# First full version of a two-layer graph network kernel (masked attention layer, degree-normalised aggregation layer, both with residual layer norm) in raw Bass with hand-placed semaphores on five engines

A Trainium2 kernel in raw Bass, reviewed for correctness before it was run.

## The reference

~~~python
import numpy as np
import jax
import jax.numpy as jnp
def _softmax(x, axis=-1):
    return jax.nn.softmax(x, axis=axis)
def _gelu(x):
    return jax.nn.gelu(x, approximate=True)
def _silu(x):
    return jax.nn.silu(x)
def _sigmoid(x):
    return jax.nn.sigmoid(x)
def _layernorm(x, axis=-1, eps=1e-05):
    m = jnp.mean(x, axis=axis, keepdims=True)
    v = jnp.var(x, axis=axis, keepdims=True)
    return (x - m) / jnp.sqrt(v + eps)
def _scatter_add(tgt, idx, src, axis=0):
    return tgt.at[idx].add(src)
def _segment_sum(src, seg, n):
    return jax.ops.segment_sum(src, seg, n)
kernel_name = 'mk_adj_resnorm_d2_adj_r2_8524ec'
def setup_inputs(seed: int=0):
    np.random.seed(seed)
    _w = jnp.asarray
    def _rec_inputs():
        import jax
        import jax.numpy as jnp
        _gk = jax.random.key(seed)
        x = -0.0002928 + 1 * jax.random.normal(jax.random.fold_in(_gk, 1), (4096, 256), jnp.float32)
        _a = jax.random.bernoulli(jax.random.fold_in(_gk, 2), 0.00390625, (4096, 4096))
        _a = jnp.logical_or(_a, jnp.swapaxes(_a, -1, -2))
        _a = jnp.logical_or(_a, jnp.eye(4096, dtype=bool))
        _af = _a.astype(jnp.float32)
        adj = _af
        return (x, adj)
    x, adj = _rec_inputs()
    def _L0_gnn_setup():
        import jax, jax.numpy as jnp
        import numpy as np
        N = 4096
        D_IN = 256
        D_OUT = 256
        NEG_BIG = -9000000000000000.0
        key = jax.random.key(seed)
        kx, ka, kw, kb, kn, ke = jax.random.split(key, 6)
        x = jax.random.normal(kx, (N, D_IN), dtype=jnp.float32)
        adj = (jax.random.uniform(ka, (N, N)) > 0.9).astype(jnp.float32)
        stdv = 1.0 / np.sqrt(D_OUT)
        weight = jax.random.uniform(kw, (D_IN, D_OUT), minval=-stdv, maxval=stdv, dtype=jnp.float32)
        bias = jax.random.uniform(kb, (D_OUT,), minval=-stdv, maxval=stdv, dtype=jnp.float32)
        node_w = jax.random.uniform(kn, (D_IN, 1), minval=-1.0, maxval=1.0, dtype=jnp.float32)
        stdv_e = 1.0 / np.sqrt(D_IN)
        edge_w = jax.random.uniform(ke, (D_IN, D_IN), minval=-stdv_e, maxval=stdv_e, dtype=jnp.float32)
        return {'x': x, 'adj': adj, 'weight': weight, 'bias': bias, 'node_w': node_w, 'edge_w': edge_w}
    _L0_gnn_all = _L0_gnn_setup()
    _L0_gnn_in = {k: v for k, v in _L0_gnn_all.items() if k in ('weight', 'bias', 'node_w', 'edge_w')}
    del _L0_gnn_all
    def _L1_gnn_setup():
        import jax, jax.numpy as jnp
        import numpy as np
        N, NIN, NOUT = (4096, 256, 256)
        key = jax.random.key(seed)
        k1, k2, k3 = jax.random.split(key, 3)
        H = jax.random.normal(k1, (N, NIN), dtype=jnp.float32)
        adj_matrix = jax.random.uniform(k2, (N, N), dtype=jnp.float32)
        W = jax.random.normal(k3, (NOUT, NIN), dtype=jnp.float32) / np.sqrt(NIN)
        b = jnp.zeros((NOUT,), dtype=jnp.float32)
        return {'H': H, 'adj_matrix': adj_matrix, 'W': W, 'b': b}
    _L1_gnn_all = _L1_gnn_setup()
    _L1_gnn_in = {k: v for k, v in _L1_gnn_all.items() if k in ('W', 'b')}
    del _L1_gnn_all
    return {'x': x, 'adj': adj, 'L0_gnn_weight': _L0_gnn_in['weight'], 'L0_gnn_bias': _L0_gnn_in['bias'], 'L0_gnn_node_w': _L0_gnn_in['node_w'], 'L0_gnn_edge_w': _L0_gnn_in['edge_w'], 'L1_gnn_W': _L1_gnn_in['W'], 'L1_gnn_b': _L1_gnn_in['b']}
def reference(x, adj, L0_gnn_weight, L0_gnn_bias, L0_gnn_node_w, L0_gnn_edge_w, L1_gnn_W, L1_gnn_b):
    import jax
    import jax.numpy as jnp
    def _L0_gnn_ref(x, adj, weight, bias, node_w, edge_w):
        import jax, jax.numpy as jnp
        import numpy as np
        N = 4096
        D_IN = 256
        D_OUT = 256
        NEG_BIG = -9000000000000000.0
        node_att = jax.nn.softmax(x @ node_w, axis=0)
        h = x @ edge_w
        e = h @ h.T
        e = jnp.where(adj > 0, e, NEG_BIG)
        edge_att = jax.nn.softmax(e, axis=1)
        combined_att = node_att * edge_att
        support = x @ weight
        output = adj * combined_att @ support
        return output + bias
    def _L1_gnn_ref(H, adj_matrix, W, b):
        import jax, jax.numpy as jnp
        import numpy as np
        N, NIN, NOUT = (4096, 256, 256)
        n = adj_matrix.shape[0]
        A = adj_matrix + jnp.eye(n, dtype=adj_matrix.dtype)
        deg = jnp.sum(A, axis=0)
        d = deg ** (-0.5)
        d = jnp.where(jnp.isinf(d), 0.0, d)
        A = d[:, None] * A * d[None, :]
        Hm = A @ H
        out = jnp.tanh(Hm @ W.T + b)
        return out
    x = _layernorm(x + _L0_gnn_ref(x, adj, L0_gnn_weight, L0_gnn_bias, L0_gnn_node_w, L0_gnn_edge_w), axis=-1)
    x = _layernorm(x + _L1_gnn_ref(x, adj, L1_gnn_W, L1_gnn_b), axis=-1)
    return x
_drawn_inputs = setup_inputs
def setup_inputs(seed=0):
    import zlib
    import numpy as np
    out = dict(_drawn_inputs(seed))
    spreads = {'L1_gnn_b': (0.0, 0.1)}
    factors = {'L0_gnn_weight': 108.49, 'L0_gnn_node_w': 62.425}
    for name, (base, spread) in spreads.items():
        noise = np.random.default_rng([zlib.crc32(name.encode()), seed]).standard_normal(out[name].shape)
        drawn = base * np.exp(spread * noise) if base else spread * noise
        out[name] = jnp.asarray(drawn.astype(out[name].dtype))
    for name, factor in factors.items():
        out[name] = (out[name] * factor).astype(out[name].dtype)
    return out
~~~

## The kernel

A first version; none has passed the check yet.

The kernel computes both layers in one launch and keeps `hT`, the support matrix and the layer-one result resident in SBUF while rows of `adj` stream through two buffers. PE transposes and projects `x`, then pipelines scores, transposes and value products. DVE masks, takes row maxima and normalises; ACT does the exponentials and PSUM copies; Pool stages query blocks and sums columns for the degrees. Layer two reuses the transpose and product pipeline with `dinv`-scaled rows, then applies the linear map, tanh and layer norm. Every cross-engine dependency is carried by a counted semaphore, and dependent DVE instructions are chained through `dve_chain`.

~~~python
from contextlib import ExitStack
import concourse.bass as bass
from concourse import mybir
P = 128
ALU = mybir.AluOpType
ACT = mybir.ActivationFunctionType
AX = mybir.AxisListType
F32 = mybir.dt.float32
I32 = mybir.dt.int32
RMAX = bass.bass_isa.ReduceOp.max
RADD = bass.bass_isa.ReduceOp.add
NEG_BIG = -9000000000000000.0
EPS = 1e-5
RSQRT_SEED = 0x5F3759DF
RSQRT_STEPS = 3
def general_path(nc, x, adj, w0, b0, node_w, edge_w, w1, b1, out):
    N, D = x.shape
    NB = N // P
    KD = D // P
    CH = 512
    UN = 1024
    U = N // UN
    C = N // CH
    TJ = CH // P
    GR = CH // P
    NG = NB // GR
    with ExitStack() as ctx:
        def sb(name, shape, dt=F32):
            return ctx.enter_context(nc.sbuf_tensor(name, shape, dt))
        def psum(name, shape, dt=F32):
            return ctx.enter_context(nc.psum_tensor(name, shape, dt))
        def sem(name):
            return ctx.enter_context(nc.semaphore(name))
        hT = sb("hT", [P, KD, N])
        sup = sb("sup", [P, NB, D])
        x1 = sb("x1", [P, NB, D])
        A = sb("A", [P, 2, N])
        M = sb("M", [P, 2, N])
        colsum = sb("colsum", [P, N])
        negs = sb("negs", [P, 2, CH])
        PT = sb("PT", [P, 4, CH])
        hI = sb("hI", [P, 2, KD, P])
        edge_sb = sb("edge_sb", [P, KD, D])
        w0n = sb("w0n", [P, KD, D + 1])
        w1T = sb("w1T", [P, KD, D])
        b0_sb = sb("b0_sb", [P, D])
        b1_sb = sb("b1_sb", [P, D])
        ident = sb("ident", [P, P])
        ones = sb("ones", [P, P])
        logits = sb("logits", [P, NB])
        att = sb("att", [P, NB])
        small = sb("small", [P, 8])
        unitmax = sb("unitmax", [P, U])
        negmax = sb("negmax", [P, 2])
        unitsum = sb("unitsum", [P, 2, U])
        rowscale = sb("rowscale", [P, 4])
        stats = sb("stats", [P, 6])
        meanvar = sb("meanvar", [P, 2])
        nv = sb("nv", [P, NB])
        ny = sb("ny", [P, NB])
        nt = sb("nt", [P, NB])
        dinv = sb("dinv", [P, NB])
        y = sb("y", [P, D])
        hm = sb("hm", [P, D])
        hmT = sb("hmT", [P, KD, P])
        th = sb("th", [P, D])
        obuf = sb("obuf", [P, 2, D])
        w1_sb = obuf
        b0_row, b1_row = y[0:1, :], hm[0:1, :]
        xg = [A[:, b, 0:GR * D].rearrange("p (r d) -> p r d", r=GR) for b in range(2)]
        xT = [M[:, b, 0:KD * CH].rearrange("p (k n) -> p k n", k=KD) for b in range(2)]
        E = [psum(f"E{i}", [P, UN]) for i in range(2)]
        T = [psum(f"T{i}", [P, CH]) for i in range(2)]
        O = [psum(f"O{i}", [P, CH]) for i in range(2)]
        S4 = T + O
        w_loaded = sem("w_loaded")
        x1_loaded = sem("x1_loaded")
        xg_loaded = sem("xg_loaded")
        a_loaded = [sem(f"a_loaded{i}") for i in range(2)]
        ident_zero = sem("ident_zero")
        consts = sem("consts")
        bias_ready = sem("bias_ready")
        bias_copied = sem("bias_copied")
        wt_ready = sem("wt_ready")
        wt_copied = sem("wt_copied")
        xt_ready = sem("xt_ready")
        xt_copied_act = sem("xt_copied_act")
        xt_copied_dve = sem("xt_copied_dve")
        h_ready = sem("h_ready")
        h_copied = sem("h_copied")
        sup_ready = sem("sup_ready")
        sup_copied = sem("sup_copied")
        node_dve = sem("node_dve")
        node_pool = sem("node_pool")
        node_act = sem("node_act")
        att_ready = sem("att_ready")
        hi_staged = sem("hi_staged")
        x_biased = sem("x_biased")
        a_summed = sem("a_summed")
        a_used = sem("a_used")
        e_ready = sem("e_ready")
        e_masked = sem("e_masked")
        negmax_ready = sem("negmax_ready")
        exp_done = sem("exp_done")
        p_ready = sem("p_ready")
        t_ready = sem("t_ready")
        t_copied = sem("t_copied")
        pv_done = sem("pv_done")
        o_read = sem("o_read")
        deg_ready = sem("deg_ready")
        g_ready = sem("g_ready")
        hm_ready = sem("hm_ready")
        hmt_ready = sem("hmt_ready")
        hmt_copied = sem("hmt_copied")
        lin_ready = sem("lin_ready")
        lin_biased = sem("lin_biased")
        tanh_done = sem("tanh_done")
        y_ready = sem("y_ready")
        stored = sem("stored")
        dve_chain = sem("dve_chain")
        x_groups = x.rearrange("(g r p) d -> g p r d", p=P, r=GR)
        x_rows = x.rearrange("(b p) d -> p b d", p=P)
        adj_rows = adj.rearrange("(b p) n -> b p n", p=P)
        out_rows = out.rearrange("(b p) d -> b p d", p=P)
        block = ctx.enter_context(nc.Block())
        @block.sync
        def _(sp):
            sp.dma_start(edge_sb[:, :, :], edge_w.rearrange("(k p) d -> p k d", p=P)).then_inc(w_loaded, 16)
            sp.dma_start(w0n[:, :, 0:D], w0.rearrange("(k p) d -> p k d", p=P)).then_inc(w_loaded, 16)
            sp.dma_start(w0n[:, :, D:D + 1], node_w.rearrange("(k p) d -> p k d", p=P),
                         allow_slow_non_contiguous=True).then_inc(w_loaded, 16)
            sp.dma_start(w1_sb[:, :, :], w1.rearrange("(k p) d -> p k d", p=P)).then_inc(w_loaded, 16)
            sp.dma_start(b0_row[:, :], b0.rearrange("(a d) -> a d", a=1)).then_inc(w_loaded, 16)
            sp.dma_start(b1_row[:, :], b1.rearrange("(a d) -> a d", a=1)).then_inc(w_loaded, 16)
            for g in range(2):
                sp.dma_start(xg[g], x_groups[g]).then_inc(xg_loaded, 16)
            with sp.Fori(2, NG - 1, 2) as g0:
                for b in range(2):
                    g = g0 + b
                    sp.wait_ge(xt_ready, g - 1)
                    sp.dma_start(xg[b], x_groups[bass.ds(g, 1)].rearrange("a p r d -> (a p) r d")
                                 ).then_inc(xg_loaded, 16)
            sp.dma_start(x1[:, :, :], x_rows).then_inc(x1_loaded, 16)
            sp.wait_ge(xt_ready, NG)
            for b in range(2):
                sp.dma_start(A[:, b, :], adj_rows[b]).then_inc(a_loaded[b], 16)
            with sp.Fori(2, NB - 1, 2) as i0:
                for b in range(2):
                    i = i0 + b
                    sp.wait_ge(a_used, i - 1)
                    sp.wait_ge(a_summed, i - 1)
                    sp.dma_start(A[:, b, :], adj_rows[bass.ds(i, 1)].rearrange("a p n -> (a p) n")
                                 ).then_inc(a_loaded[b], 16)
            for b in range(2):
                sp.wait_ge(a_used, NB - 1 + b)
                sp.wait_ge(a_summed, NB - 1 + b)
                sp.dma_start(A[:, b, :], adj_rows[b]).then_inc(a_loaded[b], 16)
            with sp.Fori(0, NB - 3, 2) as j0:
                for b in range(2):
                    j = j0 + b
                    sp.wait_ge(t_ready, C * (NB + 1) + C * j)
                    sp.dma_start(A[:, b, :], adj_rows[bass.ds(j + 2, 1)].rearrange("a p n -> (a p) n")
                                 ).then_inc(a_loaded[b], 16)
                    sp.wait_ge(y_ready, j + 1)
                    sp.dma_start(out_rows[bass.ds(j, 1)].rearrange("a p d -> (a p) d"), obuf[:, b, :]
                                 ).then_inc(stored, 16)
            for b in range(2):
                sp.wait_ge(y_ready, NB - 1 + b)
                sp.dma_start(out_rows[NB - 2 + b], obuf[:, b, :]).then_inc(stored, 16)
            sp.wait_ge(stored, 16 * NB)
        @block.tensor
        def _(pe):
            pe.wait_ge(consts, 3)
            pe.wait_ge(w_loaded, 96)
            nc.tensor.matmul(O[0][:, 0:D], ones[0:1, :], b0_row[:, :], start=True, stop=True)
            nc.tensor.matmul(O[1][:, 0:D], ones[0:1, :], b1_row[:, :], start=True, stop=True
                             ).then_inc(bias_ready, 1)
            for k in range(KD):
                for o in range(KD):
                    last = nc.tensor.transpose(T[0][:, (k * KD + o) * P:(k * KD + o + 1) * P],
                                               w1_sb[:, o, k * P:(k + 1) * P], ident[:, :])
            last.then_inc(wt_ready, 1)
            def transpose_group(g, b):
                pe.wait_ge(xg_loaded, 16 * (g + 1))
                for k in range(KD):
                    for r in range(GR):
                        last = nc.tensor.transpose(E[0][:, k * CH + r * P:k * CH + (r + 1) * P],
                                                   xg[b][:, r, k * P:(k + 1) * P], ident[:, :])
                last.then_inc(xt_ready, 1)
            def project_group(g, b):
                pe.wait_ge(xt_copied_act, g + 1)
                pe.wait_ge(xt_copied_dve, g + 1)
                pe.wait_ge(h_copied, g)
                for m in range(KD):
                    for k in range(KD):
                        last = nc.tensor.matmul(E[1][:, m * CH:(m + 1) * CH], edge_sb[:, k, m * P:(m + 1) * P],
                                                xT[b][:, k, :], start=(k == 0), stop=(k == KD - 1))
                last.then_inc(h_ready, 1)
                pe.wait_ge(sup_copied, g)
                for r in range(GR):
                    for k in range(KD):
                        last = nc.tensor.matmul(S4[r][:, 0:D + 1], xT[b][:, k, r * P:(r + 1) * P], w0n[:, k, :],
                                                start=(k == 0), stop=(k == KD - 1))
                last.then_inc(sup_ready, 1)
            def next_transpose(g, b):
                pe.wait_ge(xt_copied_act, g)
                pe.wait_ge(xt_copied_dve, g)
                transpose_group(g, b)
            transpose_group(0, 0)
            pe.wait_ge(bias_copied, 1)
            pe.wait_ge(wt_copied, 1)
            with pe.Fori(0, NG - 3, 2) as g0:
                for b in range(2):
                    next_transpose(g0 + b + 1, (b + 1) % 2)
                    project_group(g0 + b, b)
            next_transpose(NG - 1, 1)
            project_group(NG - 2, 0)
            project_group(NG - 1, 1)
            def scores(i, b, first=False):
                pe.wait_ge(hi_staged, i + 1)
                for u in range(U):
                    if not (first and u < 2):
                        pe.wait_ge(e_masked, U * i + u - 1)
                    for c in range(UN // CH):
                        col = u * UN + c * CH
                        for k in range(KD):
                            last = nc.tensor.matmul(E[u % 2][:, c * CH:(c + 1) * CH], hI[:, b, k, :],
                                                    hT[:, k, col:col + CH], start=(k == 0), stop=(k == KD - 1))
                    last.then_inc(e_ready, 1)
            def transpose_chunk(n, c, src, first=False):
                if not (first and c < 2):
                    pe.wait_ge(t_copied, C * n + c - 1)
                for t in range(TJ):
                    col = c * CH + t * P
                    last = nc.tensor.transpose(T[c % 2][:, t * P:(t + 1) * P], src[:, col:col + P], ident[:, :])
                last.then_inc(t_ready, 1)
            def product_chunk(n, b, c):
                pe.wait_ge(t_copied, C * n + c + 1)
                for t in range(TJ):
                    last = nc.tensor.matmul(O[b][:, 0:D], PT[:, c % 4, t * P:(t + 1) * P], sup[:, c * TJ + t, :],
                                            start=(c == 0 and t == 0), stop=(c == C - 1 and t == TJ - 1))
                last.then_inc(pv_done, 1)
            def attend(i, b, first=False):
                for c in range(C):
                    if c % 2 == 0:
                        pe.wait_ge(p_ready, U * i + c // 2 + 1)
                    transpose_chunk(i, c, M[:, b, :], first)
                    if c == 1 and not first:
                        pe.wait_ge(o_read, i - 1)
                    if c > 0:
                        product_chunk(i, b, c - 1)
                product_chunk(i, b, C - 1)
            pe.wait_ge(h_copied, NG)
            pe.wait_ge(sup_copied, NG)
            scores(0, 0, first=True)
            scores(1, 1)
            attend(0, 0, first=True)
            scores(2, 0)
            nc_first = True
            pe.wait_ge(o_read, 0)
            attend(1, 1)
            with pe.Fori(2, NB - 3, 2) as i0:
                for b in range(2):
                    scores(i0 + b + 1, (b + 1) % 2)
                    attend(i0 + b, b)
            scores(NB - 1, 1)
            attend(NB - 2, 0)
            attend(NB - 1, 1)
            pe.wait_ge(a_summed, NB)
            for t in range(NB):
                last = nc.tensor.matmul(E[0][:, t:t + 1], colsum[:, t * P:(t + 1) * P], ones[:, 0:1],
                                        start=True, stop=True)
            last.then_inc(deg_ready, 1)
            def hm_transpose(j):
                pe.wait_ge(hm_ready, j + 1)
                for k in range(KD):
                    last = nc.tensor.transpose(E[0][:, k * P:(k + 1) * P], hm[:, k * P:(k + 1) * P], ident[:, :])
                last.then_inc(hmt_ready, 1)
            def hm_linear(j):
                pe.wait_ge(hmt_copied, j + 1)
                pe.wait_ge(lin_biased, j)
                for k in range(KD):
                    last = nc.tensor.matmul(E[1][:, 0:D], hmT[:, k, :], w1T[:, k, :],
                                            start=(k == 0), stop=(k == KD - 1))
                last.then_inc(lin_ready, 1)
            def aggregate(j, b, first=False):
                n = NB + j
                pe.wait_ge(a_loaded[b], 16 * (NB // 2) + 8 * (j - b) + 16)
                for c in range(C):
                    transpose_chunk(n, c, A[:, b, :])
                    if c == 1:
                        pe.wait_ge(o_read, n - 1)
                    if c > 0:
                        if first:
                            pe.wait_ge(g_ready, TJ * c)
                        product_chunk(n, b, c - 1)
                    if c == 3 and not first:
                        hm_transpose(j - 1)
                    if c == 5 and not first:
                        hm_linear(j - 1)
                if first:
                    pe.wait_ge(g_ready, NB)
                product_chunk(n, b, C - 1)
            aggregate(0, 0, first=True)
            aggregate(1, 1)
            with pe.Fori(2, NB - 1, 2) as j0:
                for b in range(2):
                    aggregate(j0 + b, b)
            hm_transpose(NB - 1)
            hm_linear(NB - 1)
        @block.gpsimd
        def _(pool):
            nc.gpsimd.memset(ident[:, :], 0.0).then_inc(ident_zero, 1)
            nc.gpsimd.memset(ones[:, :], 1.0).then_inc(consts, 1)
            pool.wait_ge(ident_zero, 1)
            nc.gpsimd.affine_select(out=ident[:, :], in_=ident[:, :], compare_op=ALU.not_equal, fill=1.0, base=0,
                                    pattern=[[-1, P]], channel_multiplier=1).then_inc(consts, 1)
            nc.gpsimd.memset(colsum[:, :], 0.0).then_inc(consts, 1)
            pool.wait_ge(bias_copied, 1)
            pool.wait_ge(x1_loaded, 16)
            pool.wait_ge(h_copied, NG)
            def stage(i, b):
                nc.gpsimd.tensor_copy(hI[:, b, :, :], hT[:, :, bass.ds(i * P, P)]).then_inc(hi_staged, 1)
            def add_bias(i):
                nc.gpsimd.tensor_tensor(x1[:, bass.ds(i, 1), :].rearrange("p a d -> p (a d)"),
                                        x1[:, bass.ds(i, 1), :].rearrange("p a d -> p (a d)"), b0_sb[:, :],
                                        ALU.add).then_inc(x_biased, 1)
            def add_columns(i, b):
                pool.wait_ge(a_loaded[b], 8 * (i - b) + 16)
                pool.wait_ge(a_summed, i)
                nc.gpsimd.tensor_tensor(colsum[:, :], colsum[:, :], A[:, b, :], ALU.add).then_inc(a_summed, 1)
            stage(0, 0)
            stage(1, 1)
            pool.wait_ge(node_dve, 1)
            nc.gpsimd.partition_all_reduce(small[:, 1:2], small[:, 0:1], P, RMAX).then_inc(node_pool, 1)
            pool.wait_ge(node_act, 1)
            nc.gpsimd.partition_all_reduce(small[:, 4:5], small[:, 3:4], P, RADD).then_inc(node_pool, 1)
            pool.wait_ge(consts, 3)
            add_bias(0)
            add_columns(0, 0)
            add_bias(1)
            add_columns(1, 1)
            with pool.Fori(2, NB - 1, 2) as i0:
                for b in range(2):
                    i = i0 + b
                    pool.wait_ge(e_ready, U * (i - 1))
                    stage(i, b)
                    add_bias(i)
                    add_columns(i, b)
        @block.scalar
        def _(act):
            act.wait_ge(bias_ready, 1)
            nc.scalar.copy(b0_sb[:, :], O[0][:, 0:D])
            nc.scalar.copy(b1_sb[:, :], O[1][:, 0:D]).then_inc(bias_copied, 1)
            act.wait_ge(wt_ready, 1)
            nc.scalar.copy(w1T[:, :, :], T[0][:, :].rearrange("p (k n) -> p k n", k=KD)).then_inc(wt_copied, 1)
            def copy_group(g, b, first=False):
                act.wait_ge(xt_ready, g + 1)
                if not first:
                    act.wait_ge(sup_ready, g - 1)
                nc.scalar.copy(xT[b][:, 0, :], E[0][:, 0:CH]).then_inc(xt_copied_act, 1)
            def copy_h(g):
                act.wait_ge(h_ready, g + 1)
                nc.scalar.copy(hT[:, :, bass.ds(g * CH, CH)], E[1][:, :].rearrange("p (k n) -> p k n", k=KD)
                               ).then_inc(h_copied, 1)
            copy_group(0, 0, first=True)
            copy_group(1, 1, first=True)
            with act.Fori(0, NG - 3, 2) as g0:
                for b in range(2):
                    copy_h(g0 + b)
                    copy_group(g0 + b + 2, b)
            copy_h(NG - 2)
            copy_h(NG - 1)
            act.wait_ge(node_dve, 2)
            nc.scalar.activation(att[:, :], logits[:, :], ACT.Exp, bias=small[:, 2:3], scale=1.0,
                                 accum_out=small[:, 3:4]).then_inc(node_act, 1)
            def exps(i, b, u):
                if u == 0:
                    act.wait_ge(negmax_ready, i + 1)
                nc.scalar.activation(M[:, b, u * UN:(u + 1) * UN], M[:, b, u * UN:(u + 1) * UN], ACT.Exp,
                                     bias=negmax[:, b:b + 1], scale=1.0,
                                     accum_out=unitsum[:, b, u:u + 1]).then_inc(exp_done, 1)
            def copy_transposed(n, c, first=False):
                act.wait_ge(t_ready, C * n + c + 1)
                if not (first and c < 4):
                    act.wait_ge(pv_done, C * n + c - 3)
                nc.scalar.copy(PT[:, c % 4, :], T[c % 2][:, :]).then_inc(t_copied, 1)
            def attend(i, b, first=False, last=False):
                for c in range(C):
                    copy_transposed(i, c, first)
                    if c % 2 and not last:
                        exps(i + 1, (b + 1) % 2, c // 2)
            for u in range(U):
                exps(0, 0, u)
            attend(0, 0, first=True)
            attend(1, 1)
            with act.Fori(2, NB - 3, 2) as i0:
                for b in range(2):
                    attend(i0 + b, b)
            attend(NB - 2, 0)
            attend(NB - 1, 1, last=True)
            def aggregate(j, first=False):
                for c in range(C):
                    copy_transposed(NB + j, c)
                    if c == 4 and not first:
                        copy_hmT(j - 1)
                    if c == 7 and not first:
                        tanh(j - 1)
            def copy_hmT(j):
                act.wait_ge(hmt_ready, j + 1)
                nc.scalar.copy(hmT[:, :, :], E[0][:, 0:D].rearrange("p (k n) -> p k n", k=KD)
                               ).then_inc(hmt_copied, 1)
            def tanh(j):
                act.wait_ge(lin_biased, j + 1)
                nc.scalar.activation(th[:, :], th[:, :], ACT.Tanh).then_inc(tanh_done, 1)
            aggregate(0, first=True)
            with act.Fori(1, NB, 1) as j:
                aggregate(j)
            copy_hmT(NB - 1)
            tanh(NB - 1)
        @block.vector
        def _(dve):
            links = [0]
            def link(ins):
                links[0] = links[0] + 1
                ins.then_inc(dve_chain, 1)
                dve.wait_ge(dve_chain, links[0])
            def rsqrt(v, r, t):
                link(nc.vector.tensor_scalar(r.bitcast(I32), v.bitcast(I32), -0.5, float(RSQRT_SEED),
                                             ALU.mult, ALU.add))
                for _ in range(RSQRT_STEPS):
                    link(nc.vector.scalar_tensor_tensor(out=t, in0=r, scalar=-0.5, in1=r, op0=ALU.mult,
                                                        op1=ALU.mult))
                    link(nc.vector.tensor_tensor(t, t, v, ALU.mult))
                    link(nc.vector.scalar_tensor_tensor(out=r, in0=t, scalar=1.5, in1=r, op0=ALU.add,
                                                        op1=ALU.mult))
            def copy_group(g, b, first=False):
                dve.wait_ge(xt_ready, g + 1)
                if not first:
                    dve.wait_ge(sup_ready, g - 1)
                nc.vector.tensor_copy(xT[b][:, 1, :], E[0][:, CH:2 * CH]).then_inc(xt_copied_dve, 1)
            def copy_support(g):
                dve.wait_ge(sup_ready, g + 1)
                for r in range(GR):
                    nc.vector.tensor_copy(sup[:, bass.ds(g * GR + r, 1), :].rearrange("p a d -> p (a d)"),
                                          S4[r][:, 0:D])
                    last = nc.vector.tensor_copy(logits[:, bass.ds(g * GR + r, 1)], S4[r][:, D:D + 1])
                last.then_inc(sup_copied, 1)
            copy_group(0, 0, first=True)
            copy_group(1, 1, first=True)
            with dve.Fori(0, NG - 3, 2) as g0:
                for b in range(2):
                    copy_support(g0 + b)
                    copy_group(g0 + b + 2, b)
            copy_support(NG - 2)
            copy_support(NG - 1)
            def mask_and_max(i, b):
                dve.wait_ge(a_loaded[b], 8 * (i - b) + 16)
                for u in range(U):
                    for c in range(UN // CH):
                        col = u * UN + c * CH
                        ins = nc.vector.tensor_scalar(negs[:, c, :], A[:, b, col:col + CH], 0.0, NEG_BIG,
                                                      ALU.is_le, ALU.mult)
                    link(ins)
                    dve.wait_ge(e_ready, U * i + u + 1)
                    dve.wait_ge(sup_copied, NG)
                    nc.vector.tensor_tensor_reduce(
                        out=M[:, b, u * UN:(u + 1) * UN], in0=E[u % 2][:, :],
                        in1=negs[:, :, :].rearrange("p c n -> p (c n)"), scale=1.0, scalar=-3.0e38, op0=ALU.add,
                        op1=ALU.max, accum_out=unitmax[:, u:u + 1]).then_inc(e_masked, 1)
                dve.wait_ge(e_masked, U * i + U)
                nc.vector.tensor_reduce(negmax[:, b:b + 1], unitmax[:, :], AX.X, ALU.max, negate=True
                                        ).then_inc(negmax_ready, 1)
            def weigh(i, b):
                for u in range(U):
                    dve.wait_ge(exp_done, U * i + u + 1)
                    cols = slice(u * UN, (u + 1) * UN)
                    ins = nc.vector.tensor_tensor(M[:, b, cols], M[:, b, cols], A[:, b, cols], ALU.mult)
                    ins.then_inc(p_ready, 1)
                dve.wait_ge(p_ready, U * i + U)
                nc.vector.sem_inc(a_used, 1)
            def normalise(dst):
                link(nc.vector.bn_stats(stats[:, :], y[:, :]))
                dve.wait_ge(sup_copied, NG)
                link(nc.vector.bn_aggr(meanvar[:, :], stats[:, :]))
                link(nc.vector.tensor_scalar(nv[:, 0:1], meanvar[:, 1:2], EPS, None, ALU.add))
                rsqrt(nv[:, 0:1], ny[:, 0:1], nt[:, 0:1])
                return nc.vector.tensor_scalar(dst, y[:, :], meanvar[:, 0:1], ny[:, 0:1], ALU.subtract, ALU.mult)
            def finish_first(i, b):
                link(nc.vector.tensor_reduce(rowscale[:, 0:1], unitsum[:, b, :], AX.X, ALU.add))
                link(nc.vector.reciprocal(rowscale[:, 1:2], rowscale[:, 0:1]))
                link(nc.vector.tensor_tensor(rowscale[:, 2:3], rowscale[:, 1:2], att[:, bass.ds(i, 1)], ALU.mult))
                dve.wait_ge(pv_done, C * (i + 1))
                dve.wait_ge(x_biased, i + 1)
                row = x1[:, bass.ds(i, 1), :].rearrange("p a d -> p (a d)")
                nc.vector.scalar_tensor_tensor(out=y[:, :], in0=O[b][:, 0:D], scalar=rowscale[:, 2:3], in1=row,
                                               op0=ALU.mult, op1=ALU.add).then_inc(o_read, 1)
                dve.wait_ge(o_read, i + 1)
                link(normalise(row))
            dve.wait_ge(sup_copied, NG)
            nc.vector.tensor_reduce(small[:, 0:1], logits[:, :], AX.X, ALU.max).then_inc(node_dve, 1)
            dve.wait_ge(node_pool, 1)
            nc.vector.tensor_scalar(small[:, 2:3], small[:, 1:2], -1.0, None, ALU.mult).then_inc(node_dve, 1)
            dve.wait_ge(node_pool, 2)
            link(nc.vector.reciprocal(small[:, 5:6], small[:, 4:5]))
            link(nc.vector.tensor_scalar(att[:, :], att[:, :], small[:, 5:6], None, ALU.mult))
            mask_and_max(0, 0)
            weigh(0, 0)
            def step(i, b):
                mask_and_max(i + 1, (b + 1) % 2)
                weigh(i + 1, (b + 1) % 2)
                finish_first(i, b)
            step(0, 0)
            before = links[0]
            step(1, 1)
            per_step = links[0] - before
            with dve.Fori(2, NB - 3, 2) as i0:
                for b in range(2):
                    links[0] = before + per_step * (i0 + b - 1)
                    step(i0 + b, b)
            links[0] = before + per_step * (NB - 3)
            step(NB - 2, 0)
            finish_first(NB - 1, 1)
            dve.wait_ge(deg_ready, 1)
            link(nc.vector.tensor_scalar(nv[:, :], E[0][:, 0:NB], 1.0, None, ALU.add))
            rsqrt(nv[:, :], ny[:, :], nt[:, :])
            link(nc.vector.tensor_scalar(nt[:, :], nv[:, :], 0.0, None, ALU.not_equal))
            link(nc.vector.tensor_tensor(dinv[:, :], ny[:, :], nt[:, :], ALU.mult))
            with dve.Fori(0, NB, 1) as j:
                nc.vector.tensor_scalar(sup[:, bass.ds(j, 1), :].rearrange("p a d -> p (a d)"),
                                        x1[:, bass.ds(j, 1), :].rearrange("p a d -> p (a d)"),
                                        dinv[:, bass.ds(j, 1)], None, ALU.mult).then_inc(g_ready, 1)
            dve.wait_ge(g_ready, NB)
            def scale_rows(j, b):
                dve.wait_ge(pv_done, C * (NB + 1) + C * j)
                g = sup[:, bass.ds(j, 1), :].rearrange("p a d -> p (a d)")
                nc.vector.tensor_tensor(y[:, :], O[b][:, 0:D], g, ALU.add).then_inc(o_read, 1)
                dve.wait_ge(o_read, NB + j + 1)
                nc.vector.tensor_scalar(hm[:, :], y[:, :], dinv[:, bass.ds(j, 1)], None, ALU.mult
                                        ).then_inc(hm_ready, 1)
            def bias_linear(j):
                dve.wait_ge(lin_ready, j + 1)
                nc.vector.tensor_tensor(th[:, :], E[1][:, 0:D], b1_sb[:, :], ALU.add).then_inc(lin_biased, 1)
            def finish_second(j, b, first=False):
                dve.wait_ge(tanh_done, j + 1)
                if not first:
                    dve.wait_ge(stored, 16 * (j - 1))
                row = x1[:, bass.ds(j, 1), :].rearrange("p a d -> p (a d)")
                link(nc.vector.tensor_tensor(y[:, :], th[:, :], row, ALU.add))
                normalise(obuf[:, b, :]).then_inc(y_ready, 1)
            def tail(j, b, first=False):
                bias_linear(j)
                finish_second(j, b, first)
            scale_rows(0, 0)
            tail(0, 0, first=True)
            scale_rows(1, 1)
            before2 = links[0]
            tail(1, 1, first=True)
            per_tail = links[0] - before2
            with dve.Fori(2, NB - 1, 2) as j0:
                for b in range(2):
                    scale_rows(j0 + b, b)
                    links[0] = before2 + per_tail * (j0 + b - 1)
                    tail(j0 + b, b)
_INS = ['x', 'adj', 'L0_gnn_weight', 'L0_gnn_bias', 'L0_gnn_node_w', 'L0_gnn_edge_w', 'L1_gnn_W', 'L1_gnn_b']
_OUTS = [((4096, 256), 'float32')]
def kernel(**inputs):
    import numpy as _np
    import concourse.bacc as _bacc
    from concourse import mybir as _mybir
    from concourse.bass_utils import run_bass_kernel_spmd as _run
    nc = _bacc.Bacc("TRN2", target_bir_lowering=False, num_devices=1)
    arrays, args = {}, []
    for name in _INS:
        a = _np.ascontiguousarray(inputs[name])
        arrays[f"in_{name}_dram"] = a
        args.append(nc.dram_tensor(f"in_{name}_dram", a.shape, _mybir.dt.from_np(a.dtype), kind="ExternalInput").ap())
    for i, (shape, dtype) in enumerate(_OUTS):
        dt = _mybir.dt.from_np(_np.dtype(dtype))
        args.append(nc.dram_tensor(f"out_{i}_dram", shape, dt, kind="ExternalOutput").ap())
    general_path(nc, *args)
    r = _run(nc, [arrays], core_ids=[0])
    got = tuple(r.results[0][f"out_{i}_dram"] for i in range(len(_OUTS)))
    return got[0]
~~~

## The check

The check is the build for the chip, then a run in the instruction-level simulator with its race detector on. The run must end, and the outputs must be finite and agree with the reference within bounds. The ways it can end:

A. it passes
B. a data race: two accesses to the same memory (SBUF, PSUM or DRAM) that nothing orders, a PSUM bank conflict among them
C. a semaphore race: a wait that different increments can meet, or an increment or clear that is not ordered with a wait and can change what the wait sees
D. deadlock or hang: instructions wait on each other for ever, whether the build finds the cycle, the simulator stops, or the run times out
E. NaN or inf turns up in an output or on the way
F. wrong values: finite, but they differ from the reference by more than the check allows
G. a read of memory that was never written or still holds another tile's data, or an access out of bounds
H. the build refuses the kernel: no space, an operand or instruction that the hardware rules do not allow, or a check of the builder such as low-precision accumulation
I. the chip stops the program with an error

## The review, before the run

**Space.** The SBUF tensors add up to about 206 KiB per partition, against roughly 208 usable. `E` takes four PSUM banks and `T` and `O` take two each, eight in all. Both fit.

**Projection phase.**
- ACT reads `E[0][:, 0:CH]` and DVE reads `E[0][:, CH:2 * CH]`, which are different banks.
- `next_transpose(g)` waits for both copies of group g-1.
- `xT[b]` is rewritten only after `sup_ready >= g - 1`.
- `S4` is guarded by `sup_copied`, and `E[1]` by `h_copied`.

**Attention phase.**
- Score unit 4i+u waits for `e_masked >= 4i+u-1`, which matches two `E` buffers.
- `T` waits for index-1, `PT` for `pv_done >= index-3`, and `O[b]` for `o_read >= i-1`. All are right for depths 2, 4 and 2.
- Rewriting `M[b]` follows `e_ready` of scores(i+1), which PE issues after attend(i-1).
- `unitsum` and `negmax` are protected through `negmax_ready` and `exp_done`.
- `hI[b]` is restaged after `e_ready >= U * (i - 1)`.

**Adjacency loads.** `a_loaded` has one semaphore per buffer. Each reload waits for `a_used` and `a_summed`, or in the layer-two loop for `t_ready`, so one load per semaphore is in flight. Thresholds run 16, 32, … 256, then 272 in layer two, and they match.

**DVE chain.** There are 21 links per step and 14 per tail. The loop bases `before + per_step * (i0 + b - 1)` and `before2 + per_tail * (j0 + b - 1)` agree with the peeled trips. Read-after-write pairs are linked or waited. Rewriting `negs` after the reduce has read it is only a same-engine write after read, in order; whether the detector accepts that order is not settled here.

**Layer two.** `hm_transpose(j-1)` at c=3, `copy_hmT` after c=4, `hm_linear` at c=5 and `tanh` after c=7 form no cycle with SP or DVE. `sup` is overwritten only after all 256 phase-one products.

**Numerics.** The masked max always includes the diagonal. The rsqrt seed with three Newton steps reaches fp32 accuracy. The identity term is added as `g`, and the degree gets +1. The `w1T` layout gives W transposed.

**Least trusted: DMA semaphores shared by loads in flight together.** SP issues both initial loads back to back:

`sp.dma_start(xg[g], x_groups[g]).then_inc(xg_loaded, 16)`

for g = 0 and 1, with no wait between them. PE then runs `pe.wait_ge(xg_loaded, 16 * (g + 1))`, so it waits for 16 while 32 increments are outstanding. The Trainium skill's DMA page says a transfer's 16 increments come from engines that finish independently. It adds that a shared count can pass on a later transfer's early increments, and asks for one semaphore per in-flight slot. For example, 10 increments from group 0 and 6 from group 1 satisfy the wait while part of `xg[0]` is still stale.

Issuing both from SP does not repair this, since completion is not FIFO per issuing engine. The earlier wait on `w_loaded` concerns other DMAs. The steady loop keeps the fault: load g starts at `xt_ready >= g - 1`, while load g-1 may still be in flight.

`stored` has the same shape. `dve.wait_ge(stored, 16 * (j - 1))` must mean that stores 0 to j-2 are complete. SP may already have issued store j-1, whose increments count too, so `obuf[b]` could be rewritten while store j-2 still reads it.

`w_loaded` is safe because its only wait is for the full 96. `x1_loaded` has a single DMA. The contrast with `a_loaded[b]` makes `xg_loaded` the likely first report, at PE's first group. The repair is one semaphore per `xg` buffer and one per `obuf` half. The main uncertainty is whether the detector treats same-queue DMAs as ordered.

Chances: A 0.15, B 0.13, C 0.57, D 0.03, E 0.02, F 0.03, G 0.02, H 0.04, I 0.01.

Forecast: C

## The result

The version failed with a semaphore race.

~~~text
SemaphoreRace: PE (I-179) waits for semaphore $102 xg_loaded >= 16, which can be met by SP (I-58) (incremented it to 16) and also by SP (I-59) (incremented it to 32): on hardware the wait may pass after either.
~~~

## The repair

A later version passed the same check. Against the failing version:

~~~diff
--- before.py
+++ after.py
@@ -18,7 +18,7 @@
     NB = N // P
     KD = D // P
     CH = 512
-    UN = 1024
+    UN = CH
     U = N // UN
     C = N // CH
     TJ = CH // P
@@ -60,6 +60,7 @@
         ny = sb("ny", [P, NB])
         nt = sb("nt", [P, NB])
         dinv = sb("dinv", [P, NB])
+        scratch = sb("scratch", [P, 1])
         y = sb("y", [P, D])
         hm = sb("hm", [P, D])
         hmT = sb("hmT", [P, KD, P])
@@ -69,13 +70,15 @@
         b0_row, b1_row = y[0:1, :], hm[0:1, :]
         xg = [A[:, b, 0:GR * D].rearrange("p (r d) -> p r d", r=GR) for b in range(2)]
         xT = [M[:, b, 0:KD * CH].rearrange("p (k n) -> p k n", k=KD) for b in range(2)]
-        E = [psum(f"E{i}", [P, UN]) for i in range(2)]
+        E4 = psum("E4", [P, 4 * CH])
+        E = [E4[:, i * CH:(i + 1) * CH] for i in range(4)]
+        EA, EB = E4[:, 0:2 * CH], E4[:, 2 * CH:4 * CH]
         T = [psum(f"T{i}", [P, CH]) for i in range(2)]
         O = [psum(f"O{i}", [P, CH]) for i in range(2)]
         S4 = T + O
         w_loaded = sem("w_loaded")
         x1_loaded = sem("x1_loaded")
-        xg_loaded = sem("xg_loaded")
+        xg_loaded = [sem(f"xg_loaded{i}") for i in range(2)]
         a_loaded = [sem(f"a_loaded{i}") for i in range(2)]
         ident_zero = sem("ident_zero")
         consts = sem("consts")
@@ -116,7 +119,7 @@
         lin_biased = sem("lin_biased")
         tanh_done = sem("tanh_done")
         y_ready = sem("y_ready")
-        stored = sem("stored")
+        stored = [sem(f"stored{i}") for i in range(2)]
         dve_chain = sem("dve_chain")
         x_groups = x.rearrange("(g r p) d -> g p r d", p=P, r=GR)
         x_rows = x.rearrange("(b p) d -> p b d", p=P)
@@ -133,13 +136,13 @@
             sp.dma_start(b0_row[:, :], b0.rearrange("(a d) -> a d", a=1)).then_inc(w_loaded, 16)
             sp.dma_start(b1_row[:, :], b1.rearrange("(a d) -> a d", a=1)).then_inc(w_loaded, 16)
             for g in range(2):
-                sp.dma_start(xg[g], x_groups[g]).then_inc(xg_loaded, 16)
+                sp.dma_start(xg[g], x_groups[g]).then_inc(xg_loaded[g], 16)
             with sp.Fori(2, NG - 1, 2) as g0:
                 for b in range(2):
                     g = g0 + b
                     sp.wait_ge(xt_ready, g - 1)
                     sp.dma_start(xg[b], x_groups[bass.ds(g, 1)].rearrange("a p r d -> (a p) r d")
-                                 ).then_inc(xg_loaded, 16)
+                                 ).then_inc(xg_loaded[b], 16)
             sp.dma_start(x1[:, :, :], x_rows).then_inc(x1_loaded, 16)
             sp.wait_ge(xt_ready, NG)
             for b in range(2):
@@ -163,11 +166,12 @@
                                  ).then_inc(a_loaded[b], 16)
                     sp.wait_ge(y_ready, j + 1)
                     sp.dma_start(out_rows[bass.ds(j, 1)].rearrange("a p d -> (a p) d"), obuf[:, b, :]
-                                 ).then_inc(stored, 16)
+                                 ).then_inc(stored[b], 16)
             for b in range(2):
                 sp.wait_ge(y_ready, NB - 1 + b)
-                sp.dma_start(out_rows[NB - 2 + b], obuf[:, b, :]).then_inc(stored, 16)
-            sp.wait_ge(stored, 16 * NB)
+                sp.dma_start(out_rows[NB - 2 + b], obuf[:, b, :]).then_inc(stored[b], 16)
+            for b in range(2):
+                sp.wait_ge(stored[b], 16 * (NB // 2))
         @block.tensor
         def _(pe):
             pe.wait_ge(consts, 3)
@@ -181,10 +185,10 @@
                                                w1_sb[:, o, k * P:(k + 1) * P], ident[:, :])
             last.then_inc(wt_ready, 1)
             def transpose_group(g, b):
-                pe.wait_ge(xg_loaded, 16 * (g + 1))
+                pe.wait_ge(xg_loaded[b], 8 * (g - b) + 16)
                 for k in range(KD):
                     for r in range(GR):
-                        last = nc.tensor.transpose(E[0][:, k * CH + r * P:k * CH + (r + 1) * P],
+                        last = nc.tensor.transpose(EA[:, k * CH + r * P:k * CH + (r + 1) * P],
                                                    xg[b][:, r, k * P:(k + 1) * P], ident[:, :])
                 last.then_inc(xt_ready, 1)
             def project_group(g, b):
@@ -193,7 +197,7 @@
                 pe.wait_ge(h_copied, g)
                 for m in range(KD):
                     for k in range(KD):
-                        last = nc.tensor.matmul(E[1][:, m * CH:(m + 1) * CH], edge_sb[:, k, m * P:(m + 1) * P],
+                        last = nc.tensor.matmul(EB[:, m * CH:(m + 1) * CH], edge_sb[:, k, m * P:(m + 1) * P],
                                                 xT[b][:, k, :], start=(k == 0), stop=(k == KD - 1))
                 last.then_inc(h_ready, 1)
                 pe.wait_ge(sup_copied, g)
@@ -219,13 +223,11 @@
             def scores(i, b, first=False):
                 pe.wait_ge(hi_staged, i + 1)
                 for u in range(U):
-                    if not (first and u < 2):
-                        pe.wait_ge(e_masked, U * i + u - 1)
-                    for c in range(UN // CH):
-                        col = u * UN + c * CH
-                        for k in range(KD):
-                            last = nc.tensor.matmul(E[u % 2][:, c * CH:(c + 1) * CH], hI[:, b, k, :],
-                                                    hT[:, k, col:col + CH], start=(k == 0), stop=(k == KD - 1))
+                    if not (first and u < 4):
+                        pe.wait_ge(e_masked, U * i + u - 3)
+                    for k in range(KD):
+                        last = nc.tensor.matmul(E[u % 4], hI[:, b, k, :], hT[:, k, u * UN:(u + 1) * UN],
+                                                start=(k == 0), stop=(k == KD - 1))
                     last.then_inc(e_ready, 1)
             def transpose_chunk(n, c, src, first=False):
                 if not (first and c < 2):
@@ -242,8 +244,7 @@
                 last.then_inc(pv_done, 1)
             def attend(i, b, first=False):
                 for c in range(C):
-                    if c % 2 == 0:
-                        pe.wait_ge(p_ready, U * i + c // 2 + 1)
+                    pe.wait_ge(p_ready, U * i + c + 1)
                     transpose_chunk(i, c, M[:, b, :], first)
                     if c == 1 and not first:
                         pe.wait_ge(o_read, i - 1)
@@ -256,8 +257,6 @@
             scores(1, 1)
             attend(0, 0, first=True)
             scores(2, 0)
-            nc_first = True
-            pe.wait_ge(o_read, 0)
             attend(1, 1)
             with pe.Fori(2, NB - 3, 2) as i0:
                 for b in range(2):
@@ -358,10 +357,10 @@
                 act.wait_ge(xt_ready, g + 1)
                 if not first:
                     act.wait_ge(sup_ready, g - 1)
-                nc.scalar.copy(xT[b][:, 0, :], E[0][:, 0:CH]).then_inc(xt_copied_act, 1)
+                nc.scalar.copy(xT[b][:, 0, :], EA[:, 0:CH]).then_inc(xt_copied_act, 1)
             def copy_h(g):
                 act.wait_ge(h_ready, g + 1)
-                nc.scalar.copy(hT[:, :, bass.ds(g * CH, CH)], E[1][:, :].rearrange("p (k n) -> p k n", k=KD)
+                nc.scalar.copy(hT[:, :, bass.ds(g * CH, CH)], EB.rearrange("p (k n) -> p k n", k=KD)
                                ).then_inc(h_copied, 1)
             copy_group(0, 0, first=True)
             copy_group(1, 1, first=True)
@@ -388,8 +387,8 @@
             def attend(i, b, first=False, last=False):
                 for c in range(C):
                     copy_transposed(i, c, first)
-                    if c % 2 and not last:
-                        exps(i + 1, (b + 1) % 2, c // 2)
+                    if not last:
+                        exps(i + 1, (b + 1) % 2, c)
             for u in range(U):
                 exps(0, 0, u)
             attend(0, 0, first=True)
@@ -425,6 +424,8 @@
                 links[0] = links[0] + 1
                 ins.then_inc(dve_chain, 1)
                 dve.wait_ge(dve_chain, links[0])
+            def carry_wait():
+                nc.vector.memset(scratch[:, :], 0.0)
             def rsqrt(v, r, t):
                 link(nc.vector.tensor_scalar(r.bitcast(I32), v.bitcast(I32), -0.5, float(RSQRT_SEED),
                                              ALU.mult, ALU.add))
@@ -438,7 +439,7 @@
                 dve.wait_ge(xt_ready, g + 1)
                 if not first:
                     dve.wait_ge(sup_ready, g - 1)
-                nc.vector.tensor_copy(xT[b][:, 1, :], E[0][:, CH:2 * CH]).then_inc(xt_copied_dve, 1)
+                nc.vector.tensor_copy(xT[b][:, 1, :], EA[:, CH:2 * CH]).then_inc(xt_copied_dve, 1)
             def copy_support(g):
                 dve.wait_ge(sup_ready, g + 1)
                 for r in range(GR):
@@ -456,18 +457,23 @@
             copy_support(NG - 1)
             def mask_and_max(i, b):
                 dve.wait_ge(a_loaded[b], 8 * (i - b) + 16)
+                def mask(u):
+                    return nc.vector.tensor_scalar(negs[:, u % 2, :], A[:, b, u * UN:(u + 1) * UN], 0.0, NEG_BIG,
+                                                   ALU.is_le, ALU.mult)
+                dve.wait_ge(e_masked, U * i)
+                ins = mask(0)
                 for u in range(U):
-                    for c in range(UN // CH):
-                        col = u * UN + c * CH
-                        ins = nc.vector.tensor_scalar(negs[:, c, :], A[:, b, col:col + CH], 0.0, NEG_BIG,
-                                                      ALU.is_le, ALU.mult)
                     link(ins)
                     dve.wait_ge(e_ready, U * i + u + 1)
-                    dve.wait_ge(sup_copied, NG)
+                    dve.wait_ge(e_masked, U * i + u)
+                    if u + 1 < U:
+                        ins = mask(u + 1)
+                    else:
+                        carry_wait()
                     nc.vector.tensor_tensor_reduce(
-                        out=M[:, b, u * UN:(u + 1) * UN], in0=E[u % 2][:, :],
-                        in1=negs[:, :, :].rearrange("p c n -> p (c n)"), scale=1.0, scalar=-3.0e38, op0=ALU.add,
-                        op1=ALU.max, accum_out=unitmax[:, u:u + 1]).then_inc(e_masked, 1)
+                        out=M[:, b, u * UN:(u + 1) * UN], in0=E[u % 4], in1=negs[:, u % 2, :], scale=1.0,
+                        scalar=-3.0e38, op0=ALU.add, op1=ALU.max, accum_out=unitmax[:, u:u + 1]
+                    ).then_inc(e_masked, 1)
                 dve.wait_ge(e_masked, U * i + U)
                 nc.vector.tensor_reduce(negmax[:, b:b + 1], unitmax[:, :], AX.X, ALU.max, negate=True
                                         ).then_inc(negmax_ready, 1)
@@ -481,7 +487,7 @@
                 nc.vector.sem_inc(a_used, 1)
             def normalise(dst):
                 link(nc.vector.bn_stats(stats[:, :], y[:, :]))
-                dve.wait_ge(sup_copied, NG)
+                carry_wait()
                 link(nc.vector.bn_aggr(meanvar[:, :], stats[:, :]))
                 link(nc.vector.tensor_scalar(nv[:, 0:1], meanvar[:, 1:2], EPS, None, ALU.add))
                 rsqrt(nv[:, 0:1], ny[:, 0:1], nt[:, 0:1])
@@ -533,6 +539,7 @@
             dve.wait_ge(g_ready, NB)
             def scale_rows(j, b):
                 dve.wait_ge(pv_done, C * (NB + 1) + C * j)
+                dve.wait_ge(y_ready, j)
                 g = sup[:, bass.ds(j, 1), :].rearrange("p a d -> p (a d)")
                 nc.vector.tensor_tensor(y[:, :], O[b][:, 0:D], g, ALU.add).then_inc(o_read, 1)
                 dve.wait_ge(o_read, NB + j + 1)
@@ -544,7 +551,7 @@
             def finish_second(j, b, first=False):
                 dve.wait_ge(tanh_done, j + 1)
                 if not first:
-                    dve.wait_ge(stored, 16 * (j - 1))
+                    dve.wait_ge(stored[b], 8 * (j - b))
                 row = x1[:, bass.ds(j, 1), :].rearrange("p a d -> p (a d)")
                 link(nc.vector.tensor_tensor(y[:, :], th[:, :], row, ALU.add))
                 normalise(obuf[:, b, :]).then_inc(y_ready, 1)
~~~

## Which parts matter

Each of these was run through the same check:

- only the part of the repair at lines 21 to 72 (from `UN = 1024`) of the failing version: was refused by the build ("IndexError: slice (Some(512), Some(640), None) for dimension 1 is out of range [0, 512] for [128, 512] /   line 584, in kernel: general_path(nc, *args) /   line 174, in general_path: @block.tensor")
- the repair without its part at lines 222 to 364 (from `if not (first and u < 2):`) of the failing version: was refused by the build ("AssertionError: tensor_copy free size mismatch: AP[0] has 1024 elements per partition, AP[1] has 512 elements per partition /   line 593, in kernel: general_path(nc, *args) /   line 354, in general_path: @block.scalar")
- the repair without its part at lines 459 to 547 (from `for u in range(U):`) of the failing version: was refused by the build ("AssertionError: custom_op TENSOR_TENSOR_REDUCE_ADD_MAX: free size mismatch: AP[0] has 512 elements per partition, AP[2] has 1024 elements per partition /   line 582, in kernel: general_path(nc, *args) /   line 420, in general_path: @block.vector")

## Why

**The fault.** One semaphore counts two DMAs that are in flight together. SP issues both first loads with nothing between them:

`for g in range(2):`
`sp.dma_start(xg[g], x_groups[g]).then_inc(xg_loaded, 16)`

PE begins the projection phase with `transpose_group(0, 0)`, whose first line is `pe.wait_ge(xg_loaded, 16 * (g + 1))`. With g = 0 the threshold is 16, and no other trip produces that value. The report's counts match: I-58 takes `xg_loaded` to 16 and I-59 takes it to 32, so they are the loads into `xg[0]` and `xg[1]`.

No line makes the second load start only after PE's wait has passed. The earlier `pe.wait_ge(w_loaded, 96)` concerns six other DMAs. A count of 16 therefore does not identify which load supplied it, yet PE goes on to read `xg[0]`.

The steady loop has the same weakness. Load 2 is issued once `xt_ready >= 1`, when group 0 has been transposed but load 1 may still be landing. Load 2's increments can then help meet the wait for 32 that guards `xg[1]`. The printed report names only the first such wait.

**What removes it.** `xg_loaded` becomes a list of two semaphores, each load increments its own buffer's semaphore, and PE waits with `pe.wait_ge(xg_loaded[b], 8 * (g - b) + 16)`.

The thresholds are right: buffer b receives loads b, b+2, and so on, so after load g its count is 16·((g − b)/2 + 1) = 8(g − b) + 16. At most one load per semaphore is in flight, because load g+2 waits for `xt_ready >= g + 1`. That means group g has been transposed, which itself required load g in full. This cures the fault: the wait now means that the data has landed.

**The same pattern in `stored`.** The repair also splits `stored` by `obuf` half, with `dve.wait_ge(stored[b], 8 * (j - b))`. In the failing version `16 * (j - 1)` could be met with the help of store j−1 while store j−2 was still reading `obuf[b]`. By the code this is the same kind of fault. The printed report does not name it, so no run shows whether the checker would have stopped there.

**Unrelated to this message.**
- `UN = CH`, the tensor `E4` with its four slices and `EA`/`EB`, and the per-chunk `p_ready` and `exps` calls change the granularity and depth of the score pipeline.
- Removing `nc_first` and `pe.wait_ge(o_read, 0)` changes nothing, since a wait for 0 always holds.
- The extra `e_masked` waits and `dve.wait_ge(y_ready, j)` order DVE work on `negs` and `y`. `carry_wait()` writes `scratch` and adds no wait itself; it stands where `normalise` had a `sup_copied` wait and before the last reduce of `mask_and_max`. None touches `xg_loaded`.

**What the part runs decide.** All three were refused by the build, for a slice out of range or for free-size mismatches. They show only that the `UN`/`E` edits must go in together. None reached the race detector.

**Not settled.** A smaller repair of the reported fault, by the code, is the `xg_loaded` split alone: its declaration, two `then_inc` calls and one wait (not run alone). Whether the check would then have stopped at `stored`, or at the DVE orderings that the repair also tightened, is not shown.

## On a chip

Yes, it could do harm: PE could transpose a partly landed `xg[0]`, which would give wrong `hT` columns and `sup` rows with no error. The Trainium skill's DMA page reports, measured on trn2, partitions of a fresh chunk still reading stale when two in-flight DMAs shared one semaphore, and it was gone with one semaphore per buffer. No chip run of this kernel is shown, and the work PE does before this wait may make the event rare without excluding it.

## The review in hindsight

The forecast was right in letter, semaphore and place: it named the two initial loads, the wait for 16 and `xg_loaded` as the likely first report at PE's first group. The deciding step was to count 32 outstanding increments against a threshold of 16, and then to reject the `w_loaded` wait and same-engine issue as ordering. Comparing `xg_loaded` with the per-buffer `a_loaded[b]` supported it. The doubt it left open, whether same-queue DMAs count as ordered, is answered by the report for the increments of these two loads: they do not.

The review also named `stored`, which the repair split in the same way.

One passage was thinner than the rest. "Rewriting `negs` after the reduce has read it is only a same-engine write after read, in order" was asserted without a line of code to close it, and the rewriting of `y` in `scale_rows` was not listed at all. The repair adds `e_masked` and `y_ready` waits at those places. No run shows that either was needed.

## What to carry to other kernels

For every wait on a DMA semaphore, count how many increments can be outstanding when the wait is reached. If a later DMA that the threshold does not include can already be in flight on the same semaphore together with the earlier one, the threshold does not prove that the earlier one has landed, even when one engine issued both. Give each buffer slot its own semaphore and check that the slot's next DMA cannot start until every wait for its previous DMA has passed. Apply the same count to stores that guard the reuse of an output buffer, and to prologue loads issued back to back.
